# A change to a kernel

A Trainium2 kernel in raw Bass for eight cores. Each change is traced through the code before it is run; then its result is given, and at the end why.

## The inputs

From the reference program:

~~~python
kernel_name = 'mk_recurrent_d1_jaxref_1024_3e0c96'
def setup_inputs(seed: int = 0):
    np.random.seed(seed)
    _w = jnp.asarray
    def _L0_attn_setup():
        import jax, jax.numpy as jnp
        import numpy as np
        B, S, D, H, DOUT = (4, 2048, 1024, 4, 1024)
        key = jax.random.key(seed)
        ks = jax.random.split(key, 11)
        x = jax.random.normal(ks[0], (B, S, D), dtype=jnp.float32)
        phase = jax.random.normal(ks[1], (H, D), dtype=jnp.float32) * 0.02
        sc = 1.0 / np.sqrt(D)
        Wq = jax.random.normal(ks[2], (D, H * D), dtype=jnp.float32) * sc
        bq = jnp.zeros((H * D,), dtype=jnp.float32)
        Wk = jax.random.normal(ks[3], (D, H * D), dtype=jnp.float32) * sc
        bk = jnp.zeros((H * D,), dtype=jnp.float32)
        Wv = jax.random.normal(ks[4], (D, H * D), dtype=jnp.float32) * sc
        bv = jnp.zeros((H * D,), dtype=jnp.float32)
        Wo = jax.random.normal(ks[5], (H * D, DOUT), dtype=jnp.float32) / np.sqrt(H * D)
        bo = jnp.zeros((DOUT,), dtype=jnp.float32)
        return {'x': x, 'phase': phase, 'Wq': Wq, 'bq': bq, 'Wk': Wk, 'bk': bk, 'Wv': Wv, 'bv': bv, 'Wo': Wo, 'bo': bo}
    _L0_attn_in = _L0_attn_setup()
    def _L0_ffn_setup():
        import jax, jax.numpy as jnp
        import numpy as np
        B, T, D = (2, 2048, 1024)
        E, DFF, TOPK = (8, 4096, 2)
        TEMPERATURE = 1.0
        key = jax.random.key(seed)
        k_x, k_w1, k_w2, k_r = jax.random.split(key, 4)
        x = jax.random.normal(k_x, (B, T, D), dtype=jnp.float32)
        W1 = jax.random.normal(k_w1, (E, DFF, D), dtype=jnp.float32) * 0.02
        W2 = jax.random.normal(k_w2, (E, D, DFF), dtype=jnp.float32) * 0.02
        Wr = jax.random.normal(k_r, (E, D), dtype=jnp.float32) * 0.02
        return {'x': x, 'W1': W1, 'W2': W2, 'Wr': Wr}
    _L0_ffn_in = _L0_ffn_setup()
    _d = {
        "L0_attn_x": _L0_attn_in["x"],
        "L0_attn_phase": _L0_attn_in["phase"],
        "L0_attn_Wq": _L0_attn_in["Wq"],
        "L0_attn_bq": _L0_attn_in["bq"],
        "L0_attn_Wk": _L0_attn_in["Wk"],
        "L0_attn_bk": _L0_attn_in["bk"],
        "L0_attn_Wv": _L0_attn_in["Wv"],
        "L0_attn_bv": _L0_attn_in["bv"],
        "L0_attn_Wo": _L0_attn_in["Wo"],
        "L0_attn_bo": _L0_attn_in["bo"],
        "L0_ffn_W1": _L0_ffn_in["W1"],
        "L0_ffn_W2": _L0_ffn_in["W2"],
        "L0_ffn_Wr": _L0_ffn_in["Wr"],
    }
    _x0 = _d["L0_attn_x"]
    _d["L0_attn_x"] = jax.random.normal(jax.random.fold_in(jax.random.key(seed), 1), (2, 8192, 1024), dtype=_x0.dtype)
    del _x0
    return _d
~~~

## The kernel

This version passes the check below. Parts that the changes do not touch are left out, as marked.

~~~python
import contextlib
import numpy as np
import ml_dtypes
import concourse.bass as bass
import concourse.mybir as mybir
from concourse.bass_utils import run_bass_kernel_spmd
F32, BF16 = mybir.dt.float32, mybir.dt.bfloat16
I32 = mybir.dt.int32
AF = mybir.ActivationFunctionType
ALU = mybir.AluOpType
AX = mybir.AxisListType
D = 1024
H = 4
NG = 4
E = 8
NT = 39
NSTEP = 2 * NT
NPAIR = NT
NSLOT = NT * 128
NONE = 16384
RING = 45056
PI2 = 1.5707963267948966
SBUF0 = 16512
def build_program():
    nc = bass.Bass("TRN2", target_bir_lowering=False)
    xf = nc.dram_tensor("xf", [2048, D], F32, kind="ExternalInput").ap()
    xr = nc.dram_tensor("xr", [2048, D], F32, kind="ExternalInput").ap()
    wqk_p = nc.dram_tensor("wqk_p", [8, 128, 8192], F32, kind="ExternalInput").ap()
    wv_p = nc.dram_tensor("wv_p", [8, 128, 4096], F32, kind="ExternalInput").ap()
    wo_p = nc.dram_tensor("wo_p", [2, 8, 128, 2048], F32, kind="ExternalInput").ap()
    wg = nc.dram_tensor("wg", [8192, 8192], F32, kind="ExternalInput").ap()
    wrt_h = nc.dram_tensor("wrt_h", [128, 64], F32, kind="ExternalInput").ap()
    phct_h = nc.dram_tensor("phct_h", [128, 32], F32, kind="ExternalInput").ap()
    bqk_h = nc.dram_tensor("bqk_h", [128, 64], F32, kind="ExternalInput").ap()
    bv_h = nc.dram_tensor("bv_h", [8, 512], F32, kind="ExternalInput").ap()
    bo_h = nc.dram_tensor("bo_h", [1, D], F32, kind="ExternalInput").ap()
    eyeb_h = nc.dram_tensor("eyeb_h", [128, 128], BF16, kind="ExternalInput").ap()
    eyef_h = nc.dram_tensor("eyef_h", [128, 128], F32, kind="ExternalInput").ap()
    tri_h = nc.dram_tensor("tri_h", [128, 256], BF16, kind="ExternalInput").ap()
    rc_h = nc.dram_tensor("rc_h", [128, 184], F32, kind="ExternalInput").ap()
    x_slots = nc.dram_tensor("x_slots", [NSLOT, D], BF16, kind="Internal").ap()
    xT_scr = nc.dram_tensor("xT_scr", [NT * 128, D], BF16, kind="Internal").ap()
    y_scr = [nc.dram_tensor(f"y_scr{i}", [NSLOT, 512], F32, kind="Internal").ap() for i in range(2)]
    out_d = nc.dram_tensor("out", [2048, D], F32, kind="ExternalOutput").ap()
    ctx = contextlib.ExitStack()
    with ctx:
        psa = lambda name: ctx.enter_context(nc.psum_tensor(name, [128, 512], F32))
        sem = lambda name: ctx.enter_context(nc.semaphore(name=name))
        size = {F32: 4, BF16: 2, I32: 4}
        def at(off, name, cols, dt):
            return nc.alloc_sbuf_tensor_at(name, [128, cols], dt, offset=SBUF0 + off)[:], \
                off + cols * size[dt]
        o = 0
        eyeb, o = at(o, "eyeb", 128, BF16)
# ... lines 55 to 79 left out
        RA, RB, RC, RD = R, R + 90112, R + 122880, R + 155648
        assert RD + 16384 <= 212800
        o = RA
        selw, o = at(o, "selw", 4096, BF16)
# ... lines 84 to 89 left out
        PR = o
# ... lines 91 to 144 left out
        rc, o = at(o, "rc", 184, F32)
        assert o <= RD + 12288, o
        ew, emask, k128 = rc[:, 0:8], rc[:, 8:72], rc[:, 72:88]
        sio, fk, c8 = rc[:, 88:88 + NSTEP], rc[:, 168:172], rc[:, 176:184]
        o = RD + 12288
        tidx, o = at(o, "tidx", 8 * NPAIR, I32)
        idx0, o = at(o, "idx0", 8, I32)
        roff, o = at(o, "roff", 80, I32)
        assert o <= RD + 14336, o
        o = RC
        big, o = at(o, "big", 8 * 16, F32)
        ev, o = at(o, "ev", 16, F32)
        sv, o = at(o, "sv", 16, F32)
        ne, o = at(o, "ne", 16, F32)
        le, o = at(o, "le", NSTEP * 16, F32)
        le2, o = at(o, "le2", 256, F32)
        lne2, o = at(o, "lne2", 256, F32)
# ... lines 162 to 171 left out
        z, o = at(o, "z", 48, F32)
        trg, o = at(o, "trg", 64, F32)
        hit, o = at(o, "hit", NPAIR * 64, F32)
        hz0, o = at(o, "hz0", NPAIR * 64, F32)
        rows, o = at(o, "rows", NPAIR * 8, F32)
        assert o <= RD, o
        wp = []
        for i in range(4):
            t_, o = at(RA + i * 16384, f"wp{i}", RING + 8192, BF16)
            wp.append(t_)
        assert RB - RA == 2 * RING and o <= RD
        o = RA + 65536
        xTs = []
        for i in range(4):
            t_, o = at(o, f"xTs{i}", 1024, BF16)
            xTs.append(t_)
        hs = []
        for i in range(2):
            t_, o = at(o, f"hs{i}", 512, BF16)
            hs.append(t_)
        hT = []
        for i in range(2):
            t_, o = at(o, f"hT{i}", 2048, BF16)
            hT.append(t_)
        ys = []
        for i in range(3):
            t_, o = at(o, f"ys{i}", 512, F32)
            ys.append(t_)
        assert o <= RB
        ys.append(at(RD + 14336, "ys3", 512, F32)[0])
        o = RD
        xl = []
        for i in range(2):
            t_, o = at(o, f"xl{i}", 1024, BF16)
            xl.append(t_)
        zero = xl[1]
        oo = o
        yl = []
        for i in range(2):
            t_, o = at(o, f"yl{i}", 1024, F32)
            yl.append(t_)
        assert o <= RD + 12288
        sco = []
        for g in range(4):
            t_, oo = at(oo, f"sco{g}", 512, F32)
            sco.append(t_)
        wv_s = []
        for i in range(8):
            t_, o = at((RA if i < 4 else RB) + (i % 4) * 8192, f"wv_s{i}", 4096, BF16)
            wv_s.append(t_)
        outT, o = at(RC, "outT", 16384, BF16)
        o = RA + 65536
        wo_s = []
        for i in range(5):
            t_, o = at(o, f"wo_s{i}", 2048, BF16)
            wo_s.append(t_)
        v_sb = []
        for i in range(4):
            t_, o = at(o, f"v_sb{i}", 512, BF16)
            v_sb.append(t_)
        assert o <= RB
        o = RA + 32768
        gT = []
        for i in range(8):
            t_, o = at(o, f"gT{i}", 512, BF16)
            gT.append(t_)
        zx = []
        for i in range(4):
            t_, o = at(o, f"zx{i}", 512, F32)
            zx.append(t_)
        ya, yb = [], []
        for i in range(2):
            t_, o = at(o, f"ya{i}", 512, F32)
            ya.append(t_)
            t_, o = at(o, f"yb{i}", 512, F32)
            yb.append(t_)
        bvp = []
        for i in range(3):
            t_, o = at(o, f"bvp{i}", 512, F32)
            bvp.append(t_)
        bo_r, o = at(o, "bo_r", 1024, BF16)
        assert o <= RA + 65536, o
        dg, o = at(RD, "dg", 8192, BF16)
        bank = [psa(f"bank{i}") for i in range(8)]
        sc = bank[0:4]
        pj = bank[4:6]
        rb = bank[6]
        xtp = bank[7][:].bitcast(BF16)
        hb = bank[4:6]
        htp = [bank[6][:].bitcast(BF16), xtp]
        yk = bank[0:4]
        pv = bank[4:6]
# ... lines 264 to 276 left out
        s_xn = sem("xn_ready")
        s_xtp = sem("xn_transposed")
        s_xte = sem("xT_evicted")
        s_w0 = [sem(f"wqk_first_landed{i}") for i in range(4)]
        s_pan = [sem("wqk_landed0"), sem("wqk_landed1")]
        s_blk = sem("qk_block")
        s_blke = sem("qk_evicted")
        s_prod = sem("prod_ready")
        s_sel = sem("score_sums")
        s_zi = sem("slots_zeroed")
        s_fx = [sem("fx_landed0"), sem("fx_landed1")]
        s_lg = sem("logits_mm")
        s_rt = sem("router_steps")
        s_ged = sem("gate_exp")
        s_pre = sem("ranks_mm")
        s_slot = sem("slots_ready")
        s_tab = sem("run_tables_ready")
        s_disp = sem("rows_dispatched")
        s_xl = [sem(f"slot_rows_landed{i}") for i in range(2)]
        s_wp = [sem(f"weight_piece_landed{i}") for i in range(4)]
        s_xst = [sem(f"xTs_stored{i}") for i in range(4)]
        s_xrl = [sem(f"xTs_reloaded{i}") for i in range(4)]
        s_hm = sem("h_mm")
        s_sil = sem("h_evicted")
        s_htp = sem("h_transposed")
        s_hte = sem("hT_evicted")
        s_p2 = sem("piece2_used")
        s_ym = sem("y_mm")
        s_ye = sem("y_evicted")
        s_yst = [sem(f"y_stored{i}") for i in range(4)]
        s_yl = [sem("y_reloaded0"), sem("y_reloaded1")]
        s_sco = sem("scores_scaled")
        s_sct = sem("scores_transposed")
        s_atn = sem("scores_copied")
# ... lines 311 to 329 left out
        MISC_SP = 3 * 16
        NU = 32
        NW = 128
        def out_rows(i):
            g, nhf, h = i // 8, (i // 4) % 2, i % 4
            r = h * 512 + g * 128
            return slice(r, r + 128), slice(nhf * 512, (nhf + 1) * 512)
        def combine_at(i):
            return 8 + 3 * i if i < 8 else 4 * i + 1
        half_tile_at = {combine_at(i): i for i in range(8 * NG)}
        def tile_of(i):
            return (i % 4) * 4 + i // 8
        with nc.Block() as block:
            @block.sync
            def _(e):
                def load_slots(i):
                    t = i % NT
                    if i >= 2:
                        e.wait_ge(s_xtp, 32 + i - 1)
                    e.dma_start(out=xl[i % 2],
                                in_=x_slots[t * 128:(t + 1) * 128, :]).then_inc(s_xl[i % 2], 16)
                def store_xTs(i):
                    e.wait_ge(s_xte, 32 + i + 1)
                    e.dma_start(out=xT_scr[i * 128:(i + 1) * 128, :],
                                in_=xTs[i % 4]).then_inc(s_xst[i % 4], 16)
                def reload_xTs(i):
                    t = i - NT
                    e.wait_ge(s_xst[t % 4], 16 * (t // 4 + 1))
                    if i - 4 < NT:
                        e.wait_ge(s_xst[i % 4], 16 * ((i - 4) // 4 + 1))
                    e.wait_ge(s_hm, 8 * ((i - 4) // 2 + 1))
                    e.dma_start(out=xTs[i % 4],
                                in_=xT_scr[t * 128:(t + 1) * 128, :]).then_inc(s_xrl[i % 4], 16)
                def reload_y(i):
                    t = i % NT
                    e.wait_ge(s_ye, 2 * (i - 1))
                    for nh in range(2):
                        j = 2 * t + nh
                        e.wait_ge(s_yst[j % 4], 16 * (j // 4 + 1))
                        e.dma_start(out=yl[i % 2][:, nh * 512:(nh + 1) * 512],
                                    in_=y_scr[nh][t * 128:(t + 1) * 128, :]).then_inc(s_yl[i % 2], 16)
                def store_y(i):
                    t = i % NT
                    for nh in range(2):
                        j = 2 * i + nh
                        e.wait_ge(s_ye, j + 1)
                        e.dma_start(out=y_scr[nh][t * 128:(t + 1) * 128, :],
                                    in_=ys[j % 4]).then_inc(s_yst[j % 4], 16)
                def load_x(i):
                    if i >= 4:
                        e.wait_ge(s_od[i % 4], 16 * (i // 4))
                    rows, cols = out_rows(i)
                    e.dma_start(out=zx[i % 4], in_=xr[rows, cols]).then_inc(s_zx[i % 4], 16)
                def store_out(i):
                    rows, cols = out_rows(i)
                    e.wait_ge(s_fo, i + 1)
                    e.dma_start(out=out_d[rows, cols], in_=zx[i % 4]).then_inc(s_od[i % 4], 16)
                def finish_group(g):
                    for i in range(g * 8, g * 8 + 4):
                        store_out(i)
                    for i in range(g * 8 + 4, g * 8 + 8):
                        load_x(i)
                    for i in range(g * 8 + 4, g * 8 + 8):
                        store_out(i)
                    if g < NG - 1:
                        for i in range(g * 8 + 8, g * 8 + 12):
                            load_x(i)
# ... lines 397 to 411 left out
                for r in range(16):
                    if r >= 2:
                        e.wait_ge(s_xn, 16 + r - 1)
                    e.dma_start(out=fx[r % 2],
                                in_=xr[r * 128:(r + 1) * 128, :]).then_inc(s_fx[r % 2], 16)
                    if r in (4, 7, 10):
                        a = (r - 4) // 3
                        e.wait_ge(s_cst, 3)
                        e.dma_start(
                            out=x_slots[a * 1664:(a + 1) * 1664, :]
                            .rearrange("(n p) c -> p n c", p=128),
                            in_=zero.unsqueeze(1).broadcast_to([128, 13, 1024])
                        ).then_inc(s_zi, 16)
                e.wait_ge(s_disp, 512)
                load_slots(0)
                load_slots(1)
                load_slots(2)
                load_slots(3)
                store_xTs(0)
                store_xTs(1)
                for i in range(NSTEP):
                    if i + 4 < NT:
                        load_slots(i + 4)
                    store_y(i)
                    if i + 2 < NT:
                        store_xTs(i + 2)
                    if NT <= i + 4 < NSTEP:
                        reload_xTs(i + 4)
                    if NT <= i + 2 < NSTEP:
                        reload_y(i + 2)
                e.wait_ge(s_ym, NSTEP)
                for g in range(NG):
                    for dc in range(8):
                        k = g * 8 + dc
                        if k >= 3:
                            e.wait_ge(s_ve, 4 * (k - 2))
                        e.dma_start(out=bvp[k % 3],
                                    in_=bv_h[dc:dc + 1, :].broadcast_to([128, 512])
                                    ).then_inc(s_bv[k % 3], 16)
                        if k == 2:
                            for i in range(4):
                                load_x(i)
                        if g > 0 and dc == 1:
                            finish_group(g - 1)
                finish_group(NG - 1)
# ... lines 457 to 459 left out
            def _(e):
                last_row = e.to_reg(8191)
                def ask_ahead(w):
                    for k in range(4):
                        if w == 0:
                            e.wait_ge(s_wp[k], 16)
                        elif k < 2:
                            e.wait_ge(s_hm, 8 * (w - 1) + 4 * k + 4)
                        elif k == 2:
                            e.wait_ge(s_p2, w)
                        else:
                            e.wait_ge(s_ym, 2 * w)
                        for place in range(2):
                            c = w * 8 + k * 2 + place
                            b = RING * (1 - place)
                            e.indirect_dma_start(
                                out=wp[k][:, b:b + 8192], out_offset=None, in_=wg[:, :],
                                in_offset=bass.IndirectOffsetOnAxis(ap=tidx[:, c:c + 1], axis=0),
                                bounds_check=last_row, oob_is_err=False).then_inc(s_wp[k], 16)
                def first_weights(k):
                    e.indirect_dma_start(
                        out=wp[k][:, RING:RING + 8192], out_offset=None, in_=wg[:, :],
                        in_offset=bass.IndirectOffsetOnAxis(ap=idx0[:, k:k + 1], axis=0)
                    ).then_inc(s_wp[k], 16)
                def gather_y(i):
                    t = tile_of(i)
                    if i >= 2:
                        e.wait_ge(s_gt, i - 1)
                    for dst, sl in ((ya, slot1), (yb, slot2)):
                        e.indirect_dma_start(
                            out=dst[i % 2], out_offset=None, in_=y_scr[(i // 4) % 2][:, :],
                            in_offset=bass.IndirectOffsetOnAxis(ap=sl[:, t:t + 1], axis=0)
                        ).then_inc(s_yg[i % 2], 16)
                def wo_panel(q):
                    r = q - 5
                    if r >= 0 and r % 8 < 7:
                        e.wait_ge(s_wod, 7 * (r // 8) + r % 8 + 1)
                    elif r >= 0:
                        e.wait_ge(s_wob, 4 * (r // 8 + 1))
                    e.dma_start(out=wo_s[q % 5],
                                in_=wo_p[(q // 8) % 2, q % 8]).then_inc(s_wo[q % 5], 16)
# ... lines 501 to 513 left out
                for t in range(16):
                    if t % 4 == 0 and t > 0:
                        e.wait_ge(s_blk, 8 * (24 + t // 4))
                    for sl in (slot1, slot2):
                        e.indirect_dma_start(
                            out=x_slots[:, :],
                            out_offset=bass.IndirectOffsetOnAxis(ap=sl[:, t:t + 1], axis=0),
                            in_=fn[t], in_offset=None).then_inc(s_disp, 16)
                e.wait_ge(s_tab, 3)
                first_weights(2)
                first_weights(3)
# ... lines 525 to 528 left out
                for w in range(NPAIR):
                    ask_ahead(w)
                e.wait_ge(s_hm, 8 * NPAIR)
                for p in range(3):
                    e.dma_start(out=wv_s[p], in_=wv_p[p]).then_inc(s_wv[p], 16)
                e.wait_ge(s_ym, NSTEP)
                e.dma_start(out=bo_r[0:1, :], in_=bo_h[:, :]).then_inc(m_bo, 16)
                for i in range(4):
                    e.wait_ge(s_yst[i], 16 * (2 * NSTEP // 4))
                gather_y(0)
                gather_y(1)
# ... lines 540 to 555 left out
                        gather_y(i)
                    for q in range(g * 16 + 5, g * 16 + 16):
                        wo_panel(q)
            @block.tensor
            def _(e):
                def transpose8(n, xn):
                    if n > 0:
                        e.wait_ge(s_xte, n)
                    for c in range(8):
                        i = e.transpose(xtp[:, c * 128:(c + 1) * 128],
                                        xn[:, c * 128:(c + 1) * 128], eyeb)
                    i.then_inc(s_xtp, 1)
                def slot_transposes(i):
                    e.wait_ge(s_xl[i % 2], 16 * (i // 2 + 1))
                    if i >= 2:
                        e.wait_ge(s_hte, 8 * (i // 2))
                    transpose8(32 + i, xl[i % 2])
                def logits(r):
                    if r == 0:
                        e.wait_ge(m_pool, 16)
                    e.wait_ge(s_xte, 16 + r + 1)
                    for dc in range(8):
                        i = e.matmul(rb[:, r * 8:(r + 1) * 8],
                                     xTr[r % 2][:, dc * 128:(dc + 1) * 128],
                                     wrt_s[:, dc * 8:(dc + 1) * 8],
                                     start=(dc == 0), stop=(dc == 7))
                    i.then_inc(s_lg, 1)
                def ranks():
                    e.wait_ge(s_rt, 13)
                    e.matmul(rb[:, 128:264], tri[:, 0:128], a17[:, 0:136], start=True, stop=False)
                    for s in range(1, 17):
                        i = e.matmul(rb[:, 128 + s * 8:264], tri[:, 128:256], a17[:, 0:(17 - s) * 8],
                                     start=False, stop=(s == 16))
                    i.then_inc(s_pre, 1)
                def score_sums(u):
                    pan, g = u // 4, u % 4
                    e.wait_ge(s_prod, 4 * (u + 1))
                    for gg in range(4):
                        for h in range(4):
                            c = ((pan * 4 + h) * 4 + gg) * 32
                            i = e.matmul(sc[g][32 * h:32 * h + 32, :], selw[:, c:c + 32],
                                         prod[(u * 4 + h) % 8][:, gg * 512:(gg + 1) * 512],
                                         start=(pan == 0 and gg == 0),
                                         stop=(pan == 7 and gg == 3))
                    i.then_inc(s_sel, 1)
                def take_place(i):
                    r = e.alloc_register(f"place{i}")
                    e.reg_load(r, roff[0:1, i:i + 1])
                    return r, e.snap(r, donate=True, min_val=0, max_val=2 * RING,
                                     guaranteed_mod_val=0, out_of_modulus=1024)
                def weights(k, v, n):
                    return wp[k][:, bass.ds((v + n * 1024) // 2, 512)]
                def free_address(k, v, n):
                    e.free_register(e.lower_val(v + (n * 1024 + SBUF0 + RA + k * 16384)))
                order = [(0, 0), (0, 1), (1, 0), (1, 1), (0, 2), (0, 3), (1, 2), (1, 3)]
                def hidden(t, q, vs):
                    x, c = order[q]
                    i, hq = 2 * t + x, 8 * t + q
                    if c == 0 and i < NT:
                        e.wait_ge(s_xte, 32 + i + 1)
                    elif c == 0:
                        first = NT + (i - NT) % 4
                        e.wait_ge(s_xrl[i % 4], 16 * ((i - first) // 4 + 1))
                    if q % 4 == 0:
                        e.wait_ge(s_wp[q // 4], 16 * (1 + 2 * (t + 1)))
                    if hq >= 2:
                        e.wait_ge(s_sil, hq - 1)
                    for dc in range(8):
                        n = (c % 2) * 8 + dc
                        m = e.matmul(hb[q % 2][:], xTs[i % 4][:, dc * 128:(dc + 1) * 128],
                                     weights(c // 2, vs[x], n), start=(dc == 0), stop=(dc == 7))
                        free_address(c // 2, vs[x], n)
                    m.then_inc(s_hm, 1)
                def hidden_transposes(t, q):
                    hq = 8 * t + q
                    e.wait_ge(s_sil, hq + 1)
                    if hq >= 2:
                        e.wait_ge(s_hte, hq - 1)
                    for f in range(4):
                        m = e.transpose(htp[q % 2][:, f * 128:(f + 1) * 128],
                                        hs[q % 2][:, f * 128:(f + 1) * 128], eyeb)
                    m.then_inc(s_htp, 1)
                def outputs(t, q, vs):
                    x, c = order[q]
                    i = 2 * t + x
                    e.wait_ge(s_hte, 8 * t + q + 1)
                    if c == 0 and i >= 2:
                        e.wait_ge(s_ye, 2 * (i - 1))
                    if q % 4 == 0:
                        e.wait_ge(s_wp[2 + q // 4], 16 * (1 + 2 * (t + 1)))
                    for f in range(4):
                        for nh in range(2):
                            n = (c % 2) * 8 + f * 2 + nh
                            m = e.matmul(yk[2 * x + nh][:],
                                         hT[x][:, c * 512 + f * 128:c * 512 + (f + 1) * 128],
                                         weights(2 + c // 2, vs[x], n),
                                         start=(c == 0 and f == 0), stop=(c == 3 and f == 3))
                            free_address(2 + c // 2, vs[x], n)
                    if c == 3:
                        m.then_inc(s_ym, 1)
                    if q == 3:
                        m.then_inc(s_p2, 1)
                def score_transposes():
                    for g in range(NG):
                        e.wait_ge(s_sco, g + 1)
                        for t in range(4):
                            i = e.transpose(sc[g][:, t * 128:(t + 1) * 128],
                                            sco[g][:, t * 128:(t + 1) * 128], eyef)
                        i.then_inc(s_sct, 1)
                    e.wait_ge(s_atn, 4)
                def expert_pair(t, places):
                    (r0, v0), (r1, v1) = places
                    vs = (v0, v1)
                    hidden(t, 0, vs)
                    for q in range(1, 8):
                        hidden(t, q, vs)
                        hidden_transposes(t, q - 1)
                    if t == 0:
                        score_transposes()
                    outputs(t, 0, vs)
                    hidden_transposes(t, 7)
                    outputs(t, 1, vs)
                    if 2 * t + 2 < NT:
                        slot_transposes(2 * t + 2)
                    outputs(t, 2, vs)
                    outputs(t, 3, vs)
                    if 2 * t + 3 < NT:
                        slot_transposes(2 * t + 3)
                    following = [take_place(i) for i in (2 * t + 2, 2 * t + 3) if i < NSTEP]
                    for q in range(4, 8):
                        outputs(t, q, vs)
                    e.free_register(r0)
                    e.free_register(r1)
                    return following
                def value(w):
                    g, dc, j = w // 32, (w // 4) % 8, w % 4
                    n = g * 4 + j
                    if g == 0 and j == 0:
                        e.wait_ge(s_wv[dc], 16)
                    if w < 2:
# ... lines 696 to 704 left out
                def mix(w):
                    n, j = (w // 32) * 4 + w % 4, w % 4
                    e.wait_ge(s_ve, w + 1)
                    e.wait_ge(s_dg, n + 1)
                    if w >= 2:
                        e.wait_ge(s_oe, w - 1)
                    for gg in range(4):
                        i = e.matmul(po[w % 2][:], v_sb[w % 4][:, gg * 128:(gg + 1) * 128],
                                     dg[:, j * 2048 + gg * 512:j * 2048 + (gg + 1) * 512],
                                     start=(gg == 0), stop=(gg == 3))
                    i.then_inc(s_o, 1)
                def project_out(g):
                    for nhf in range(2):
                        for h in range(4):
                            k = (g * 2 + nhf) * 4 + h
                            if k == 0:
                                e.wait_ge(m_bo, 16)
                                e.wait_ge(s_ye, 2 * NSTEP)
                            if k >= 4:
                                e.wait_ge(s_se, k - 3)
                            e.matmul(sc[h][:], ones[0:1, :], bo_r[0:1, nhf * 512:(nhf + 1) * 512],
                                     start=True, stop=False)
                        for dc in range(8):
# ... lines 728 to 733 left out
                            for j, h in order:
                                b = ((dc * 4 + j) * 4 + h) * 128
                                i = e.matmul(sc[h][:], outT[:, b:b + 128],
                                             wo_s[q % 5][:, j * 512:(j + 1) * 512],
                                             start=False, stop=(dc == 7 and j == 3))
                                if dc == 7 and j == 3 and h < 3:
                                    i.then_inc(s_wob, 1)
                            i.then_inc(s_wob if dc == 7 else s_wod, 1)
# ... lines 742 to 745 left out
                for u in range(NU):
                    pan, g = u // 4, u % 4
                    for b in range(8):
                        k = u * 8 + b
                        if pan == 0 and g == 0 and b % 2 == 0:
                            e.wait_ge(s_w0[b // 2], 16)
                        elif pan > 0 and g == 0 and b == 0:
                            e.wait_ge(s_pan[pan % 2], 16 * ((pan + 1) // 2 if pan % 2 else pan // 2))
                        if pan == 0 and b == 0:
                            e.wait_ge(s_xte, 4 * (g + 1))
                        if k >= 2:
                            e.wait_ge(s_blke, k - 1)
# ... lines 758 to 762 left out
                        i.then_inc(s_blk, 1)
                        if pan == 0 and g < 3 and b % 2 == 1:
                            n = 4 * (g + 1) + b // 2
                            e.wait_ge(s_xn, n + 1)
                            transpose8(n, xn_b[n % 4])
                        if b == 3 and u >= 1:
                            if u == 1:
                                e.wait_ge(s_selw, 5)
                            score_sums(u - 1)
                        if b == 5 and 4 <= u < 20:
                            e.wait_ge(s_xn, 16 + u - 3)
                            transpose8(16 + u - 4, fn[u - 4])
                        if b == 5 and 5 <= u < 21:
                            logits(u - 5)
                        if b == 5 and u == 23:
                            ranks()
                score_sums(NU - 1)
                slot_transposes(0)
                slot_transposes(1)
                e.wait_ge(s_tab, 3)
                places = [take_place(0), take_place(1)]
                for t in range(NPAIR):
                    places = expert_pair(t, places)
                value(0)
                value(1)
                mix(0)
                for w in range(2, NW):
                    value(w)
                    mix(w - 1)
                    if w % 32 == 0:
                        project_out(w // 32 - 1)
                mix(NW - 1)
                project_out(NG - 1)
            @block.scalar
            def _(e):
                def evict_xT(n):
                    e.wait_ge(s_xtp, n + 1)
                    e.copy(xT.rearrange("p (c t) -> p c t", t=2048)[:, :, n * 128:(n + 1) * 128],
                           xtp.rearrange("p (c t) -> p c t", c=8)).then_inc(s_xte, 1)
                def evict_xTr(r):
                    e.wait_ge(s_xtp, 16 + r + 1)
                    if r >= 2:
                        e.wait_ge(s_lg, r - 1)
                    e.copy(xTr[r % 2], xtp).then_inc(s_xte, 1)
                def evict_xTs(i):
                    e.wait_ge(s_xtp, 32 + i + 1)
                    if i >= 4:
                        e.wait_ge(s_xst[i % 4], 16 * (i // 4))
                    e.copy(xTs[i % 4], xtp).then_inc(s_xte, 1)
                def inverse_std(n):
                    e.wait_ge(s_ln, 2 * n + 2)
                    e.activation(lnv[:, n % 4:n % 4 + 1], mv[:, 2 * (n % 4) + 1:2 * (n % 4) + 2],
                                 AF.Ln, bias=epsc[:, 0:1]).then_inc(s_lnv, 1)
                    e.wait_ge(s_lnv, n + 1)
                    e.activation(rstd[:, n % 4:n % 4 + 1], lnv[:, n % 4:n % 4 + 1],
                                 AF.Exp, scale=-0.5).then_inc(s_rstd, 1)
                e.wait_ge(s_cst, 2)
                inverse_std(0)
                inverse_std(1)
                for n in range(4):
                    inverse_std(n + 2)
# ... lines 824 to 829 left out
                for u in range(NU):
                    pan, g = u // 4, u % 4
                    for b in range(8):
                        col = b * 8 + pan
                        e.wait_ge(s_blk, u * 8 + b + 1)
                        if b == 0 and u >= 2:
                            e.wait_ge(s_prod, 4 * (u - 1))
                        e.activation(qk[u % 2][:, b * 512:(b + 1) * 512], pj[(u * 8 + b) % 2][:],
                                     AF.Identity, bias=bqk[:, col:col + 1]).then_inc(s_blke, 1)
                        if pan == 0 and g < 3 and b % 2 == 1:
                            evict_xT(4 * (g + 1) + b // 2)
                            if g < 2:
                                inverse_std(4 * (g + 2) + b // 2)
                        if b == 2 and 4 <= u < 20:
                            inverse_std(16 + u - 4)
                        if b == 6 and 4 <= u < 20:
                            evict_xTr(u - 4)
                        if b == 3 and u == 23:
                            e.wait_ge(s_rt, 14)
                            e.activation(ed, dd, AF.Exp).then_inc(s_ged, 1)
                e.wait_ge(s_sel, NU)
                evict_xTs(0)
                evict_xTs(1)
                for t in range(NPAIR):
                    for q in range(8):
                        hq = 8 * t + q
                        e.wait_ge(s_hm, hq + 1)
                        if hq >= 2:
                            e.wait_ge(s_htp, hq - 1)
                        e.activation(hs[q % 2], hb[q % 2][:], AF.Silu).then_inc(s_sil, 1)
                    if t == 0:
                        e.wait_ge(s_sm, 2)
                        e.activation(ate, atn, AF.Exp).then_inc(s_exp, 1)
                    for i in (2 * t + 2, 2 * t + 3):
                        if i < NT:
                            evict_xTs(i)
                for w in range(NW):
                    dc, j = (w // 4) % 8, w % 4
                    e.wait_ge(s_o, w + 1)
                    if w >= 32 and w % 32 == 0:
                        e.wait_ge(s_wob, 8 * (w // 32))
                    e.copy(outT[:, (dc * 4 + j) * 512:(dc * 4 + j + 1) * 512],
                           po[w % 2][:]).then_inc(s_oe, 1)
                    if w - 2 in half_tile_at:
                        i = half_tile_at[w - 2]
                        e.wait_ge(s_yc, 2 * i + 2)
                        if i >= 8:
                            e.wait_ge(s_fo, i - 7)
                        e.activation(gT[i % 8], ya[i % 2], AF.Silu).then_inc(s_gt, 1)
            @block.vector
            def _(e):
                def stats(n, xs, xsem, xval):
                    b = bst[:, 16 * (n % 2):16 * (n % 2) + 12]
                    e.wait_ge(xsem, xval)
                    e.bn_stats(b[:, 0:6], xs[:, 0:512])
                    e.bn_stats(b[:, 6:12], xs[:, 512:1024]).then_inc(s_ln, 1)
                    e.wait_ge(s_ln, 2 * n + 1)
                    e.bn_aggr(mv[:, 2 * (n % 4):2 * (n % 4) + 2], b).then_inc(s_ln, 1)
                def norm(n, xs, xn):
                    e.wait_ge(s_rstd, n + 1)
                    if 4 <= n < 16:
                        e.wait_ge(s_xtp, n - 3)
                    e.tensor_scalar(xn, xs, mv[:, 2 * (n % 4):2 * (n % 4) + 1],
                                    rstd[:, n % 4:n % 4 + 1], ALU.subtract,
                                    ALU.mult).then_inc(s_xn, 1)
                def stats_f(n):
                    stats(n, x_st[n % 8], s_x[n % 8], 16 * (n // 8 + 1))
                def norm_f(n):
                    norm(n, x_st[n % 8], xn_b[n % 4])
                def products(u):
                    for h in range(4):
                        e.wait_ge(s_blke, u * 8 + 4 + h + 1)
                        if h == 0 and u >= 2:
                            e.wait_ge(s_sel, u - 1)
                        e.tensor_mul(
                            prod[(u * 4 + h) % 8].rearrange("p (g t) -> p g t", g=4),
                            qk[u % 2][:, (4 + h) * 512:(5 + h) * 512].unsqueeze(1)
                            .broadcast_to([128, 4, 512]),
                            qk[u % 2][:, 0:2048].rearrange("p (g t) -> p g t", g=4)
                        ).then_inc(s_prod, 1)
# ... lines 910 to 979 left out
                def runs():
                    e.tensor_copy(ev[:, 0:7], bin_[:, 0:7])
                    e.memset(ev[:, 7:8], float(NT))
                    e.tensor_scalar_add(ev[:, 8:15], bin_[:, 0:7], float(NT))
                    e.memset(ev[:, 15:16], float(NSTEP)).then_inc(s_rt, 1)
                    e.memset(sv[:, 0:1], 0.0)
                    e.wait_ge(s_rt, 29)
# ... lines 987 to 994 left out
                    e.wait_ge(s_rt, 35)
                    e.tensor_mul(by_v(le), by_v(le), all_v(ne, NSTEP)).then_inc(s_rt, 1)
                    e.tensor_mul(by_v(lne2), by_v(le2), all_v(ne, 16)).then_inc(s_rt, 1)
                    e.wait_ge(s_rt, 37)
                    e.memset(ordr[:, NSTEP:80], 0.0)
                    e.reduce_sum(ordr[:, 0:NSTEP], by_v(le), AX.X).then_inc(s_rt, 1)
                    e.reduce_sum(ordr[:, 80:96], by_v(lne2), AX.X).then_inc(s_rt, 1)
                def windows():
# ... lines 1003 to 1016 left out
                    e.tensor_scalar(roff[:, 0:NSTEP], par[:, 0:NSTEP], -2.0 * RING, 2.0 * RING,
                                    ALU.mult, ALU.add).then_inc(s_tab, 1)
                    e.tensor_mul(okn, okn, ne).then_inc(s_rt, 1)
                    tr = trg.rearrange("p (k v) -> p k v", k=4)
# ... lines 1021 to 1032 left out
                def weight_rows():
# ... lines 1034 to 1045 left out
                    e.tensor_tensor(tidx.rearrange("p (w c) -> p w c", c=8),
                                    rows.rearrange("p (w c) -> p w c", c=8),
                                    c8.unsqueeze(1).broadcast_to([128, NPAIR, 8]),
                                    ALU.add).then_inc(s_tab, 1)
                    e.tensor_scalar_add(idx0[:, 0:4], c8.rearrange("p (k c) -> p k c", c=2)[:, :, 0],
                                        cur0[:, 1:2]).then_inc(s_tab, 1)
                def evict_hT(t, q):
                    x, c = ((0, 0), (0, 1), (1, 0), (1, 1), (0, 2), (0, 3), (1, 2), (1, 3))[q]
                    e.wait_ge(s_htp, 8 * t + q + 1)
                    e.tensor_copy(hT[x][:, c * 512:(c + 1) * 512],
                                  htp[q % 2][:, 0:512]).then_inc(s_hte, 1)
                def evict_y(i):
                    e.wait_ge(s_ym, i + 1)
                    if i >= NT:
                        e.wait_ge(s_yl[i % 2], 32 * ((i - NT) // 2 + 1))
                    for nh in range(2):
                        j = 2 * i + nh
# ... lines 1063 to 1070 left out
                def evict_v(w):
                    k = w // 4
                    e.wait_ge(s_v, w + 1)
                    if w % 4 == 0:
                        e.wait_ge(s_bv[k % 3], 16 * (k // 3 + 1))
                    if w >= 4:
                        e.wait_ge(s_o, w - 3)
                    e.tensor_add(v_sb[w % 4], pv[w % 2][:], bvp[k % 3]).then_inc(s_ve, 1)
                def combine_y(i):
                    t = tile_of(i)
                    e.wait_ge(s_yg[i % 2], 32 * (i // 2 + 1))
                    e.tensor_scalar_mul(ya[i % 2], ya[i % 2], gate1[:, t:t + 1]).then_inc(s_yc, 1)
                    e.wait_ge(s_yc, 2 * i + 1)
                    e.scalar_tensor_tensor(ya[i % 2], yb[i % 2], gate2[:, t:t + 1], ya[i % 2],
                                           ALU.mult, ALU.add).then_inc(s_yc, 1)
                def diagonal(g, j):
                    n = g * 4 + j
                    if g > 0:
                        e.wait_ge(s_o, 32 * g)
                    e.tensor_mul(
                        dg[:, j * 2048:(j + 1) * 2048].rearrange("p (a t) -> p a t", a=16),
                        eyeb.unsqueeze(1).broadcast_to([128, 16, 128]),
                        atn[:, n * 16:(n + 1) * 16].unsqueeze(2).broadcast_to([128, 16, 128])
                    ).then_inc(s_dg, 1)
                def gate_s(g):
                    for nhf in range(2):
                        for h in range(4):
                            i = g * 8 + nhf * 4 + h
                            e.wait_ge(s_wob, i + 1)
                            e.wait_ge(s_gt, i + 1)
                            e.tensor_mul(gT[i % 8], gT[i % 8], sc[h][:]).then_inc(s_se, 1)
                        for h in range(4):
                            i = g * 8 + nhf * 4 + h
                            e.wait_ge(s_se, i + 1)
                            e.wait_ge(s_zx[i % 4], 16 * (i // 4 + 1))
                            e.tensor_add(zx[i % 4], zx[i % 4], gT[i % 8]).then_inc(s_fo, 1)
                e.memset(pi2c, PI2).then_inc(s_cst, 1)
                e.memset(epsc, 1e-5).then_inc(s_cst, 1)
                e.memset(zero, 0.0).then_inc(s_cst, 1)
                e.memset(a17, 0.0)
                e.memset(ones, 1.0)
# ... lines 1112 to 1159 left out
                for g in range(NG):
                    e.tensor_scalar_mul(sco[g], sc[g][:], 1.0 / 32.0).then_inc(s_sco, 1)
                for q in range(7):
                    evict_hT(0, q)
# ... lines 1164 to 1191 left out
                e.wait_ge(s_sm, 5)
                e.wait_ge(s_ye, 2 * NSTEP)
                for w in range(NW):
                    if w < 4:
# ... lines 1196 to 1267 left out
~~~

## The check

Each version is built for the chip and then run in the instruction-level simulator with its race detector on. The run must end, and the outputs must be finite and agree with the reference within bounds. A version can fail by a data race, a semaphore race, a deadlock, NaN or inf, wrong values, a read of memory that it has not written, or a refusal by the build. The simulator fills memory that was never written with NaN and refuses most reads of bytes that still belong to an earlier tile.

## Change 1, to the kernel above

~~~diff
--- before.py
+++ after.py
@@ -39,7 +39,6 @@
     tri_h = nc.dram_tensor("tri_h", [128, 256], BF16, kind="ExternalInput").ap()
     rc_h = nc.dram_tensor("rc_h", [128, 184], F32, kind="ExternalInput").ap()
     x_slots = nc.dram_tensor("x_slots", [NSLOT, D], BF16, kind="Internal").ap()
-    xT_scr = nc.dram_tensor("xT_scr", [NT * 128, D], BF16, kind="Internal").ap()
     y_scr = [nc.dram_tensor(f"y_scr{i}", [NSLOT, 512], F32, kind="Internal").ap() for i in range(2)]
     out_d = nc.dram_tensor("out", [2048, D], F32, kind="ExternalOutput").ap()
     ctx = contextlib.ExitStack()
@@ -200,11 +199,7 @@
         assert o <= RB
         ys.append(at(RD + 14336, "ys3", 512, F32)[0])
         o = RD
-        xl = []
-        for i in range(2):
-            t_, o = at(o, f"xl{i}", 1024, BF16)
-            xl.append(t_)
-        zero = xl[1]
+        zero, o = at(o + 2048, "zero", 1024, BF16)
         oo = o
         yl = []
         for i in range(2):
@@ -292,10 +287,8 @@
         s_slot = sem("slots_ready")
         s_tab = sem("run_tables_ready")
         s_disp = sem("rows_dispatched")
-        s_xl = [sem(f"slot_rows_landed{i}") for i in range(2)]
+        s_xl = [sem(f"slot_rows_landed{i}") for i in range(4)]
         s_wp = [sem(f"weight_piece_landed{i}") for i in range(4)]
-        s_xst = [sem(f"xTs_stored{i}") for i in range(4)]
-        s_xrl = [sem(f"xTs_reloaded{i}") for i in range(4)]
         s_hm = sem("h_mm")
         s_sil = sem("h_evicted")
         s_htp = sem("h_transposed")
@@ -344,22 +337,11 @@
             def _(e):
                 def load_slots(i):
                     t = i % NT
-                    if i >= 2:
-                        e.wait_ge(s_xtp, 32 + i - 1)
-                    e.dma_start(out=xl[i % 2],
-                                in_=x_slots[t * 128:(t + 1) * 128, :]).then_inc(s_xl[i % 2], 16)
-                def store_xTs(i):
-                    e.wait_ge(s_xte, 32 + i + 1)
-                    e.dma_start(out=xT_scr[i * 128:(i + 1) * 128, :],
-                                in_=xTs[i % 4]).then_inc(s_xst[i % 4], 16)
-                def reload_xTs(i):
-                    t = i - NT
-                    e.wait_ge(s_xst[t % 4], 16 * (t // 4 + 1))
-                    if i - 4 < NT:
-                        e.wait_ge(s_xst[i % 4], 16 * ((i - 4) // 4 + 1))
-                    e.wait_ge(s_hm, 8 * ((i - 4) // 2 + 1))
-                    e.dma_start(out=xTs[i % 4],
-                                in_=xT_scr[t * 128:(t + 1) * 128, :]).then_inc(s_xrl[i % 4], 16)
+                    if i >= 4:
+                        e.wait_ge(s_hm, 8 * ((i - 4) // 2 + 1))
+                    e.dma_start_transpose(out=xTs[i % 4],
+                                          in_=x_slots[t * 128:(t + 1) * 128, :]
+                                          ).then_inc(s_xl[i % 4], 16)
                 def reload_y(i):
                     t = i % NT
                     e.wait_ge(s_ye, 2 * (i - 1))
@@ -427,16 +409,10 @@
                 load_slots(1)
                 load_slots(2)
                 load_slots(3)
-                store_xTs(0)
-                store_xTs(1)
                 for i in range(NSTEP):
-                    if i + 4 < NT:
+                    if i + 4 < NSTEP:
                         load_slots(i + 4)
                     store_y(i)
-                    if i + 2 < NT:
-                        store_xTs(i + 2)
-                    if NT <= i + 4 < NSTEP:
-                        reload_xTs(i + 4)
                     if NT <= i + 2 < NSTEP:
                         reload_y(i + 2)
                 e.wait_ge(s_ym, NSTEP)
@@ -565,11 +541,6 @@
                         i = e.transpose(xtp[:, c * 128:(c + 1) * 128],
                                         xn[:, c * 128:(c + 1) * 128], eyeb)
                     i.then_inc(s_xtp, 1)
-                def slot_transposes(i):
-                    e.wait_ge(s_xl[i % 2], 16 * (i // 2 + 1))
-                    if i >= 2:
-                        e.wait_ge(s_hte, 8 * (i // 2))
-                    transpose8(32 + i, xl[i % 2])
                 def logits(r):
                     if r == 0:
                         e.wait_ge(m_pool, 16)
@@ -611,11 +582,8 @@
                 def hidden(t, q, vs):
                     x, c = order[q]
                     i, hq = 2 * t + x, 8 * t + q
-                    if c == 0 and i < NT:
-                        e.wait_ge(s_xte, 32 + i + 1)
-                    elif c == 0:
-                        first = NT + (i - NT) % 4
-                        e.wait_ge(s_xrl[i % 4], 16 * ((i - first) // 4 + 1))
+                    if c == 0:
+                        e.wait_ge(s_xl[i % 4], 16 * (i // 4 + 1))
                     if q % 4 == 0:
                         e.wait_ge(s_wp[q // 4], 16 * (1 + 2 * (t + 1)))
                     if hq >= 2:
@@ -675,12 +643,8 @@
                     outputs(t, 0, vs)
                     hidden_transposes(t, 7)
                     outputs(t, 1, vs)
-                    if 2 * t + 2 < NT:
-                        slot_transposes(2 * t + 2)
                     outputs(t, 2, vs)
                     outputs(t, 3, vs)
-                    if 2 * t + 3 < NT:
-                        slot_transposes(2 * t + 3)
                     following = [take_place(i) for i in (2 * t + 2, 2 * t + 3) if i < NSTEP]
                     for q in range(4, 8):
                         outputs(t, q, vs)
@@ -777,8 +741,6 @@
                         if b == 5 and u == 23:
                             ranks()
                 score_sums(NU - 1)
-                slot_transposes(0)
-                slot_transposes(1)
                 e.wait_ge(s_tab, 3)
                 places = [take_place(0), take_place(1)]
                 for t in range(NPAIR):
@@ -804,11 +766,6 @@
                     if r >= 2:
                         e.wait_ge(s_lg, r - 1)
                     e.copy(xTr[r % 2], xtp).then_inc(s_xte, 1)
-                def evict_xTs(i):
-                    e.wait_ge(s_xtp, 32 + i + 1)
-                    if i >= 4:
-                        e.wait_ge(s_xst[i % 4], 16 * (i // 4))
-                    e.copy(xTs[i % 4], xtp).then_inc(s_xte, 1)
                 def inverse_std(n):
                     e.wait_ge(s_ln, 2 * n + 2)
                     e.activation(lnv[:, n % 4:n % 4 + 1], mv[:, 2 * (n % 4) + 1:2 * (n % 4) + 2],
@@ -848,8 +805,6 @@
                             e.wait_ge(s_rt, 14)
                             e.activation(ed, dd, AF.Exp).then_inc(s_ged, 1)
                 e.wait_ge(s_sel, NU)
-                evict_xTs(0)
-                evict_xTs(1)
                 for t in range(NPAIR):
                     for q in range(8):
                         hq = 8 * t + q
@@ -860,9 +815,6 @@
                     if t == 0:
                         e.wait_ge(s_sm, 2)
                         e.activation(ate, atn, AF.Exp).then_inc(s_exp, 1)
-                    for i in (2 * t + 2, 2 * t + 3):
-                        if i < NT:
-                            evict_xTs(i)
                 for w in range(NW):
                     dc, j = (w // 4) % 8, w % 4
                     e.wait_ge(s_o, w + 1)
~~~

### Trace

1. Hunks in order.
- `xT_scr` (DRAM) is removed.
- `xl[0..1]` is removed, and `zero` becomes a tile of its own at RD+2048.
- `s_xl` grows from 2 to 4 semaphores. `s_xst` and `s_xrl` are removed.
- `load_slots` becomes `dma_start_transpose` from `x_slots` into `xTs[i % 4]`. `store_xTs` and `reload_xTs` are removed.
- The SP loop loads tile i+4 up to NSTEP.
- On PE, `slot_transposes` and its calls go (bank 7), and `hidden` waits on `s_xl[i % 4]`.
- On ACT, `evict_xTs` and its calls go.

2. `zero`. Formerly xl[1] lay at RD+2048..4096. Now `at(o + 2048, "zero", 1024, BF16)` gives the same bytes and leaves o = RD+4096, so `oo`, `yl` and `sco` keep their offsets. The zeroing DMAs still wait on `s_cst` 3. This closes.

3. Counts of `s_xl`. Tiles 0, 4, 8, ... post to s_xl[0], and `hidden` waits for 16*(i//4+1): i=0 needs 16, i=5 needs 32 on s_xl[1], i=40 needs 176 on s_xl[0] after loads 0, 4, ..., 40 (11 loads), and i=77 needs 320 after 20 loads. Could two loads on one semaphore be in flight together? Load i waits for `s_hm` 8*((i-4)//2+1): for i=4 that is 8, which is all of pair 0, and pair 0 had already waited for load 0. For i=77 it is 296, pairs 0..36. No mixing occurs, and the reuse of `xTs` in steady state is ordered by the same wait.

4. Deadlock on SP. At i=0, load_slots(4) waits for s_hm 8; pair 0 needs only loads 0 and 1, issued before. Then store_y(0) waits for s_ye 1. At i=40, load 44 waits for 8*21=168, pair 20, whose tiles 40 and 41 were loaded at iterations 36 and 37. At i=73, load 77 waits for pair 36. The order closes without a cycle.

5. Bank 7. With `transpose8(32 + i, ...)` gone, does the first hidden transpose into htp[1] follow ACT's last read of xtp? `logits(15)` waits for `s_xte` 32, that is evict_xTr(15), and precedes it on PE. Later odd q wait for `s_hte` hq-1. Banks 4 and 5: `score_sums(31)` waits for s_prod 128, which follows the last `s_blke`, before `hidden` writes hb. Both close.

6. Operand legality. The Trainium skill (DMA: Bandwidth & Descriptors) asks for a 2-byte dtype, an SBUF destination, HWDGE issue, a partition count in multiples of 16 and 32-byte alignment. BF16, SBUF, SP and 128 rows fit, and 2048-byte tiles keep alignment as far as R is aligned. The old eviction gave `xTs[p, c*128+t]` = x[t, c*128+p]. The source is [128,1024] and the destination is a flat [128,1024]. Whether the builder folds eight 128-column blocks that way, or asks for another output shape, is not in the printed code. This remains a doubt, not a finding. All transposes come from SP, so there is one transposing stream among the printed lines.

7. First write of `xTs`. Before the change, the first writer was ACT after `e.wait_ge(s_sel, NU)`, and the PE transposes feeding it came after `score_sums(NU - 1)`. Now loads 0..3 write `xTs` straight after `e.wait_ge(s_disp, 512)`, since the `s_hm` wait applies only from i=4. What does s_disp 512 imply? There are 32 scatters of 16. The last eight (t=12..15) are gated by `s_blk` 8*(24+3)=216, which means units 0..26. Units 27..31 are not implied: the dispatch does not wait for them, and SP has no other wait on them.

8. What lies under `xTs` at RA+65536..73728 during units 27..31? The lines declaring those tiles are left out, so the space is counted. Live buffers, sized from their uses and taking BF16 for these matmul operands:
- selw, 4096 columns: 8192 bytes.
- qk, 2 x 4096 columns: 16384.
- prod, 8 x 2048 columns: 32768.
- xT, 8 x 2048 columns: 32768.
- Two wqk panels of 8192 columns: 32768.
- fn, 16 x 1024 columns, read by the scatters: 32768.

These total 155648 bytes.

9. The room for them. RA (90112) plus RB (32768) is 122880. RC holds the router scratch (`big` to `rows`) and then first weight pieces 2 and 3, issued after s_tab. RD holds `zero`, `rc` and the index tables. The rest is below R, where RD + 16384 <= 212800 gives R <= 40768. So RA, RB and everything below R hold at most 163648, a slack of 8000 before eyeb and the other constants. The four xTs need 8192 bytes. They cannot lie wholly in unused bytes.

10. Could the bytes under them be dead anyway? Leaving out fn, or another group of 32768 bytes, the live set is 8192+16384+32768+32768+32768 = 122880, exactly RA+RB, which suggests that one such group lies below R and that RA is full. If the bytes belong to prod, qk, selw, xT or the odd panel, units 28..31 use them. The even panel carries pan 6, units 24..27. s_blk 216 ends at unit 26, so unit 27 may still read it. If they belong to fn, then s_disp 512 and the PE transposes before unit 20 would make the write safe. That placement would put 32768 bytes of the other live buffers below R instead, which the sum cannot exclude.

11. Evidence on the placement. The explicit ACT wait `s_sel, NU` preceded only `evict_xTs(0)` as its first new write; `hs` is gated by `s_hm`. That wait fits xTs lying over score operands. The assertion that RB-RA = 2*RING with an exactly fitting live set points the same way. The new DMA has no equivalent: its path is SP, after the scatters only. The Trainium skill (the big picture) says engines run in parallel and synchronize only through semaphores, so this write and the remaining uses by PE, VectorE or ACT are unordered.

12. Remaining places. `x_slots` is complete before the loads: the same s_disp wait covers the scatters, and each load may be repeated for i >= 39 since x_slots has no later printed writer. `s_xtp` and `s_xte` now stop at 32; no printed wait asks for more. Late reuse of the region by wo_s follows the pair loop, whose exact gpsimd waits are partly left out.

13. Weighing. The forecast is a data race at load_slots(0..3): transposed rows landing in xTs while the score units after 26 still use the bytes beneath. It rests on the size count and the lost `s_sel` gate. The second candidate is a refusal of the flat transpose destination by the build, which would come earlier but is not settled by printed lines.

Verdict before the run: it fails with a data race (chance of passing: 22 in 100).

### Result

The version was refused by the build.

~~~text
AssertionError: DMA transpose output [[1024, 128], [1, 1024]] ([step, size] per dimension) must address, in order, exactly what the instruction writes: on each of 128 partitions, 8 run(s) of 128 consecutive elements, one per 128 source columns. Each run starts 0 elements after the one before: the output's middle step rounded toward 0 to a multiple of 16, or 0 with no middle dimension or one of size 1. A contiguous [128, 8, 128] output always matches.
  line 1195, in kernel: _prog_cache["nc"] = build_program()
  line 336, in build_program: @block.sync
  line 408, in _: load_slots(0)
  line 342, in load_slots: e.dma_start_transpose(out=xTs[i % 4],
~~~

## Trying a fix

Step 6 left this layout as a doubt. `load_slots(0)` passes `xTs[i % 4]`, printed as `[[1024, 128], [1, 1024]]`. With no middle dimension, the message puts each of the 8 runs of 128 elements 0 elements after the last, so the flat output is not what is written. Change 1 introduced this operand. `hidden` reads block `dc` at `dc * 128`, so the repair must view the same 1024 elements as 8 blocks of 128, leaving tile and readers alone. The change also dropped a second condition, found in steps 7 to 11: ACT wrote `xTs` only after `s_sel` reached `NU`, while SP now waits only for `s_disp` 512. Score operands likely lie beneath. The same wait before `load_slots(0)` restores that order for all four first loads.

~~~diff
--- before.py
+++ after.py
@@ -340,5 +340,5 @@
                     if i >= 4:
                         e.wait_ge(s_hm, 8 * ((i - 4) // 2 + 1))
-                    e.dma_start_transpose(out=xTs[i % 4],
+                    e.dma_start_transpose(out=xTs[i % 4].rearrange("p (c t) -> p c t", c=8),
                                           in_=x_slots[t * 128:(t + 1) * 128, :]
                                           ).then_inc(s_xl[i % 4], 16)
@@ -406,4 +406,5 @@
                         ).then_inc(s_zi, 16)
                 e.wait_ge(s_disp, 512)
+                e.wait_ge(s_sel, NU)
                 load_slots(0)
                 load_slots(1)
~~~

The view has steps 1024, 128 and 1 with sizes 128, 8 and 128, the contiguous form the message accepts, and it yields the layout `hidden` reads. The wait for `s_sel` 32 follows the last score reads and cannot close a cycle, because `score_sums(31)` precedes every use of a slot load. Left-out lines might hold another reader of the bytes, or another wait on a removed semaphore; both look unlikely, so a pass is expected. Chance of passing: 80 in 100.

The patched version passed the check.

The run confirms that the build accepts the eight-block output and that outputs agree with the reference in the simulator; it was not run on a chip. The view cures the refusal. The reason for the `s_sel` hunk guesses what the left-out lines place under `xTs`, so the need for it is unproven. It gives up any overlap of loads 0 to 3 with score units 27 to 31.

## Why change 1 failed

The case turns on the shape rule that the build's message gives: a DMA transpose of more than 128 source columns needs an output pattern that names the 128-column blocks in a middle dimension. Owning the right bytes is not enough, since a flat pattern over the same 2048 bytes per partition states no step between blocks.

Before the change the rule did not apply. PE transposed each block by its own slice in `transpose8`, and ACT's `e.copy(xTs[i % 4], xtp)` was a plain copy, for which a flat operand is in order.

On a chip. The build refuses this version, so no program exists and nothing reaches a chip.

The trace in hindsight. Step 6 reached the right line and wrote "remains a doubt, not a finding". It checked dtype, engine, partitions and alignment, yet left the output's shape open, although the eight-block layout had been derived in the same step. Rejecting the flat form needs the builder's rule, which the printed code does not state.

Step 13 then ranked the race of steps 7 to 11 first, although a refusal comes before any run. No run tested that race: the failing version was never simulated, and the patched version has the `s_sel` wait. Its premise about order holds on the printed lines, where s_disp 512 implies s_blk 216, units 0 to 26. What lies under `xTs` is inferred from a size count that step 10 itself could not close, so the race is neither shown nor excluded.

To carry over. When a copy or an engine transpose is replaced by a DMA transpose of more than 128 source columns, check that the output pattern has an explicit middle dimension for the 128-column blocks, with a step that is a multiple of 16 elements, not only that its bytes, dtype and alignment fit.
